# A change to a kernel

A Trainium2 kernel in raw Bass. Each change is traced through the code before it is run; then its result is given, and at the end why.

## The inputs

The reference program's inputs, by name, type and shape:

~~~text
x: float32 [8, 256, 512]
cond_2048: float32 [8, 512]
L0_cond_coupling: float32 [512, 512]
L0_cond_bias: float32 [512]
L0_ffn_gate_up_packed: int32 [2816, 64]
L0_ffn_gate_up_scales: float16 [4, 2816]
L0_ffn_down_packed: int32 [512, 176]
L0_ffn_down_scales: float16 [11, 512]
~~~

## The kernel

This version passes the check below.

~~~python
from contextlib import ExitStack
import numpy as np
import concourse.bass as bass
from concourse import mybir
F32 = mybir.dt.float32
F16 = mybir.dt.float16
I32 = mybir.dt.int32
ALU = mybir.AluOpType
ACT = mybir.ActivationFunctionType
AX = mybir.AxisListType
B, T, N = 8, 256, 512
I = 1408
P = 128
KT = N // P
HC = KT // 2
HB = HC * B
STEPS = 16
BLOCKS = T // STEPS
STAGES = 4 * STEPS
HS = STEPS // 2
TOK = STEPS * B
UNITS = I // P
UW = 2 * KT * P + N
DT, EPSILON, ALPHA, BETA, CLAMP = 0.01, 0.08, 0.7, 0.8, 20.0
S = 65536.0
CH = DT / 2
AH = CH * EPSILON
COEF = [CH, 2 * CH, CH / 3]
STAGE_COEF = [0, 0, 1, 2]
def linear_parts():
    r, p, q1, q2, q3, q4, one = np.eye(7)
    a, b = AH, BETA
    p2 = p + a * (q1 + ALPHA * one - b * p)
    p3 = p + a * (q2 + ALPHA * one - b * p2)
    p4 = p + 2 * a * (q3 + ALPHA * one - b * p3)
    p_next = (-p + p2 + 2 * p3 + p4 + a * (q4 + ALPHA * one - b * p4)) / 3
    return np.stack([q1 + CH * (r - p), q1 + CH * (r - p2), q1 + 2 * CH * (r - p3),
                     (-q1 + q2 + 2 * q3 + q4 + CH * (r - p4)) / 3, p_next])
LINEAR = linear_parts()
ROWS = len(LINEAR)
SUM_R_PARTS = (ROWS - 1) * KT
BY_R, BY_P, BY_Q1, BY_Q2, BY_Q3, BY_Q4, BY_ONE = range(7)
CUBE = [-COEF[STAGE_COEF[i]] / (3 * S * S) for i in range(4)]
SHIFT = [(COEF[STAGE_COEF[i]] + LINEAR[i, BY_Q1 + i]) / CUBE[i] for i in range(4)]
W_SCALE = 64.0
H_SCALE = 2.0 ** -9
Y_SCALE = W_SCALE * H_SCALE
UNPACK_BUFS = 3
FP4_BITS = 2.0 ** 14
EPS = 1e-6
FFN_FIRST = 2
GU_PARTS = 4
DOWN_PARTS = 4
DOWN_LAG = 5
START_LATE = 4
CATCH_UP = 6
def ffn_schedule(late, catch_up):
    gate_ups = [(u, j) for u in range(UNITS) for j in range(2 * GU_PARTS * KT)]
    downs = [(u, j) for u in range(UNITS) for j in range(2 * DOWN_PARTS)]
    down_cost = N // 2 // P
    even = (len(gate_ups) + down_cost * (len(downs) - 2 * DOWN_PARTS)) / STAGES
    at, done, budget, s = {}, {}, 0.0, FFN_FIRST
    while gate_ups or downs:
        if s >= FFN_FIRST + late + catch_up:
            budget += even
        elif s >= FFN_FIRST + late:
            budget += even * (late + catch_up) / catch_up
        while gate_ups or downs:
            down_now = downs and s >= done.get(downs[0][0], s) + DOWN_LAG
            if not (down_now or gate_ups) or budget < (down_cost if down_now else 1):
                break
            u, j = (downs if down_now else gate_ups).pop(0)
            at.setdefault(s, []).append(("down" if down_now else "gate_up", u, j))
            budget -= down_cost if down_now else 1
            if not down_now and j == 2 * GU_PARTS * KT - 1:
                done[u] = s
        s += 1
    return at, done
class Schedule:
    def __init__(self, late, catch_up):
        self.pe, gate_up = ffn_schedule(late, catch_up)
        self.silu = {s + 1: u for u, s in gate_up.items()}
        self.h32 = {s + 2: u for u, s in gate_up.items()}
        self.hh = {s + 3: u for u, s in gate_up.items()}
        self.hl = {s + 4: u for u, s in gate_up.items()}
        self.norm_sum = max(self.pe) + 1
        self.norm_root = self.norm_sum + 1
        busy = set(self.h32) | set(self.hl) | {s + STAGES for s in (*self.h32, *self.hl)}
        free = [s for s in range(self.norm_sum + 3, 2 * STAGES) if s not in busy]
        self.norm_out = {s: n for n, s in enumerate(free[:KT])}
        self.end = max(self.norm_out) + 1
    def rest(self):
        return [{s: x for s, x in part.items() if s >= STAGES} for part in
                (self.pe, self.silu, self.h32, self.hh, self.hl)] + [self.norm_sum]
SCHEDULE = Schedule(0, 0)
FIRST_SCHEDULE = Schedule(START_LATE, CATCH_UP)
assert FIRST_SCHEDULE.rest() == SCHEDULE.rest()
assert UNITS % 2 == 1
class Signals:
    def __init__(self, new, tag, parity):
        self.parity = parity
        made = []
        def sem(name):
            made.append(new(f"{name}_{tag}"))
            return made[-1]
        self.q_ready = sem("q_ready")
        self.tanh_hi = sem("tanh_hi")
        self.tanh_32 = sem("tanh_32")
        self.tanh_lo = sem("tanh_lo")
        self.products = sem("products")
        self.squared = sem("squared")
        self.cubed = sem("cubed")
        self.local_in = sem("local_in")
        self.clipped = sem("clipped")
        self.linear0 = sem("linear0")
        self.pool_local = sem("pool_local")
        self.pool_link = sem("pool_link")
        self.p_ready = sem("p_ready")
        self.sum_r_ready = sem("sum_r_ready")
        self.drive_lo = sem("drive_lo")
        self.drive_hi = sem("drive_hi")
        self.xh_ready = sem("xh_ready")
        self.xl_ready = sem("xl_ready")
        self.gu_ready = sem("gu_ready")
        self.silu_ready = sem("silu_ready")
        self.h32_ready = sem("h32_ready")
        self.hh_ready = sem("hh_ready")
        self.hl_ready = sem("hl_ready")
        self.down_done = sem("down_done")
        self.sumsq_ready = sem("sumsq_ready")
        self.rinv_ready = sem("rinv_ready")
        self.out_ready = sem("out_ready")
        self.xres_in = sem("xres_in")
        self.osb_free = sem("osb_free")
        self.range = range(made[0].num, made[-1].num + 1)
        assert len(self.range) == len(made)
def program(nc, x, drive, cond_t, coupling_t, bias_t, packed, scales, out):
    ctx = ExitStack()
    def sb(name, shape, dt=F32):
        return ctx.enter_context(nc.sbuf_tensor(name, shape, dt))
    def sem(name):
        return ctx.enter_context(nc.semaphore(name))
    with ctx:
        coup = sb("coup", [P, KT, N])
        wscan = sb("wscan", [P, 3, 2, KT, N], F16)
        hist = sb("hist", [P, KT, STEPS, B])
        q_raw = sb("q_raw", [P, KT, B])
        q_stage = [sb(f"q_stage{i}", [P, KT, B]) for i in (2, 3, 4)]
        p_state = sb("p_state", [P, KT, B])
        p_term = sb("p_term", [P, KT, B])
        p_sum = sb("p_sum", [P, KT, B])
        th = [sb(f"th{i}", [P, KT, 2, B], F16) for i in range(2)]
        t32 = sb("t32", [P, KT, B])
        q_sq = sb("q_sq", [P, KT, B])
        q_cub = sb("q_cub", [P, KT, B])
        by = {n: sb(f"by_{n}", [P, ROWS, KT, B]) for n in ("p", "q1", "q2", "q3")}
        constant = sb("constant", [P, ROWS, KT])
        term = sb("term", [P, ROWS, KT, B])
        sum_r = sb("sum_r", [P, STEPS, ROWS, KT, B])
        linear0 = sb("linear0", [P, KT, B])
        sum_p = sb("sum_p", [P, ROWS, KT, B])
        sum_q1 = sb("sum_q1", [P, ROWS, KT, B])
        sum_q2 = sb("sum_q2", [P, ROWS, KT, B])
        sum_q3 = sb("sum_q3", [P, ROWS, KT, B])
        bias = sb("bias", [P, KT])
        dr = sb("dr", [P, STEPS, KT, B])
        wffn = sb("wffn", [P, UNITS, 2, UW], F16)
        raw = [sb(f"raw{i}", [P, UW], I32) for i in range(UNPACK_BUFS)]
        sc = [sb(f"sc{i}", [P, UW], F16) for i in range(UNPACK_BUFS)]
        nib = [sb(f"nib{i}", [P, UW], I32) for i in range(2)]
        w32 = [sb(f"w32_{i}", [P, UW]) for i in range(UNPACK_BUFS)]
        shift = sb("shift", [P, 1], I32)
        xh = [sb(f"xh{i}", [P, KT, TOK], F16) for i in range(2)]
        xl = [sb(f"xl{i}", [P, KT, TOK], F16) for i in range(2)]
        silu = [sb(f"silu{i}", [P, TOK]) for i in range(2)]
        h32 = [sb(f"h32_{i}", [P, TOK]) for i in range(2)]
        hh = [sb(f"hh{i}", [P, TOK], F16) for i in range(2)]
        hl = [sb(f"hl{i}", [P, TOK], F16) for i in range(2)]
        junk = sb("junk", [P, N])
        sumsq = sb("sumsq", [P, 1])
        meansq = sb("meansq", [P, 1])
        rinv = sb("rinv", [P, 1])
        mhalf = sb("mhalf", [P, 1])
        xres = sb("xres", [P, N])
        osb = sb("osb", [P, N])
        APART = 256
        scan_ps = ctx.enter_context(nc.psum_tensor("scan_ps", [P, 6 * APART], F32))
        gu_ps = [ctx.enter_context(nc.psum_tensor(f"gu_ps{i}", [P, 512], F32)) for i in range(2)]
        y_ps = [ctx.enter_context(nc.psum_tensor(f"y_ps{i}", [P, N], F32)) for i in range(2)]
        prod, three = [], []
        for half in range(2):
            own = scan_ps[:, half * 3 * APART:(half + 1) * 3 * APART].rearrange("p (k r) -> p k r", k=3)[:, :, 0:HB]
            prod.append(own[:, half:half + 2])
            three.append(own.rearrange("p k (c b) -> p c b k", b=B))
        local_ps = scan_ps[:, 2 * APART:4 * APART].rearrange("p (h r) -> p h r", h=2)[:, :, 0:HB]
        def halves(tile):
            return tile.rearrange("p (h c) b -> p h (c b)", h=2)
        scan_in = sem("scan_in")
        loaded = sem("loaded")
        coup_in = sem("coup_in")
        raw_in = [sem(f"raw_in{i}") for i in range(UNPACK_BUFS)]
        iota_done = sem("iota_done")
        setup_link = sem("setup_link")
        constants = sem("constants")
        coup_hi = sem("coup_hi")
        sums_set = sem("sums_set")
        dq_w32 = sem("dq_w32")
        dq_hi = sem("dq_hi")
        dq_lo = sem("dq_lo")
        stored = sem("stored")
        signals = [Signals(sem, "even", 0), Signals(sem, "odd", 1)]
        def wait_unit(engine, name, f, g, u):
            if u >= 2:
                engine.wait_ge(name(f), u - 1)
            elif g:
                engine.wait_ge(name(g), UNITS - 1 + u)
        def gate_up(pe, f, g, u, j):
            b = (u + f.parity) % 2
            half, r = divmod(j, GU_PARTS * KT)
            kt, which = divmod(r, GU_PARTS)
            part, tokens = ((0, xh), (0, xl), (1, xh), (1, xl))[which]
            col = (half * KT + kt) * P
            if j == 0:
                wait_unit(pe, lambda s: s.h32_ready, f, g, u)
            if u == 0 and half == 0 and which == 0:
                pe.wait_ge(f.xl_ready, kt + 1)
            i = nc.tensor.matmul(gu_ps[b][:, half * P:(half + 1) * P], wffn[:, u, part, col:col + P],
                                 tokens[f.parity][:, kt, :], start=(r == 0), stop=(r == GU_PARTS * KT - 1))
            if j == 2 * GU_PARTS * KT - 1:
                i.then_inc(f.gu_ready, 1)
        def down(pe, f, u, j):
            b = (u + f.parity) % 2
            if j == 0:
                pe.wait_ge(f.hl_ready, u + 1)
            which, half = divmod(j, 2)
            part, h = ((0, hh), (0, hl), (1, hh), (1, hl))[which]
            cols = slice(half * N // 2, (half + 1) * N // 2)
            i = nc.tensor.matmul(y_ps[f.parity][:, cols], h[b][:, :], wffn[:, u, part, 2 * KT * P:][:, cols],
                                 start=(u == 0 and j == 0), stop=(u == UNITS - 1 and which == DOWN_PARTS - 1),
                                 skip_group_check=True)
            if j == 2 * DOWN_PARTS - 1:
                i.then_inc(f.down_done, 1)
        def ffn_silu(act, f, g, u):
            b = (u + f.parity) % 2
            act.wait_ge(f.gu_ready, u + 1)
            wait_unit(act, lambda s: s.h32_ready, f, g, u)
            nc.scalar.activation(silu[b][:, :], gu_ps[b][:, 0:P], ACT.Silu,
                                 scale=1.0 / W_SCALE).then_inc(f.silu_ready, 1)
        def ffn_h32(dve, f, g, u):
            b = (u + f.parity) % 2
            dve.wait_ge(f.silu_ready, u + 1)
            wait_unit(dve, lambda s: s.hl_ready, f, g, u)
            nc.vector.scalar_tensor_tensor(h32[b][:, :], gu_ps[b][:, P:2 * P], H_SCALE / W_SCALE,
                                           silu[b][:, :], ALU.mult, ALU.mult).then_inc(f.h32_ready, 1)
        def ffn_hh(act, f, g, u):
            b = (u + f.parity) % 2
            act.wait_ge(f.h32_ready, u + 1)
            wait_unit(act, lambda s: s.down_done, f, g, u)
            nc.scalar.activation(hh[b][:, :], h32[b][:, :], ACT.Copy).then_inc(f.hh_ready, 1)
        def ffn_hl(dve, f, u):
            b = (u + f.parity) % 2
            dve.wait_ge(f.hh_ready, u + 1)
            nc.vector.tensor_tensor(hl[b][:, :], h32[b][:, :], hh[b][:, :], ALU.subtract).then_inc(f.hl_ready, 1)
        def hist_high(act, f, c):
            nc.scalar.activation(xh[f.parity][:, c, :], hist[:, c].rearrange("p t b -> p (t b)"), ACT.Copy,
                                 scale=1.0 / S).then_inc(f.xh_ready, 1)
        def hist_low(dve, f, c):
            dve.wait_ge(f.xh_ready, c + 1)
            nc.vector.scalar_tensor_tensor(xl[f.parity][:, c, :], hist[:, c].rearrange("p t b -> p (t b)"), 1.0 / S,
                                           xh[f.parity][:, c, :], ALU.mult, ALU.subtract).then_inc(f.xl_ready, 1)
        def norm_sum(act, f):
            act.wait_ge(f.down_done, UNITS)
            nc.scalar.activation(junk[:, :], y_ps[f.parity][:, :], ACT.Square,
                                 accum_out=sumsq[:, 0:1]).then_inc(f.sumsq_ready, 1)
        def norm_root(pool, f):
            pool.wait_ge(f.sumsq_ready, 1)
            nc.gpsimd.tensor_scalar(meansq[:, :], sumsq[:, :], 1.0 / N, EPS * Y_SCALE * Y_SCALE,
                                    ALU.mult, ALU.add).then_inc(f.rinv_ready, 1)
            pool.wait_ge(f.rinv_ready, 1)
            nc.gpsimd.tensor_tensor(rinv[:, :], meansq[:, :], mhalf[:, :], ALU.pow).then_inc(f.rinv_ready, 1)
        def norm_out(dve, f, n):
            if n == 0:
                dve.wait_ge(f.rinv_ready, 2)
                dve.wait_ge(f.xres_in, 16)
                dve.wait_ge(f.osb_free, 1)
            c = slice(n * P, (n + 1) * P)
            nc.vector.scalar_tensor_tensor(osb[:, c], y_ps[f.parity][:, c], rinv[:, 0:1], xres[:, c],
                                           ALU.mult, ALU.add).then_inc(f.out_ready, 1)
        def act_ffn(act, plan, f, g, s):
            if s in plan.silu:
                ffn_silu(act, f, g, plan.silu[s])
            if s in plan.hh:
                ffn_hh(act, f, g, plan.hh[s])
            if s == plan.norm_sum:
                norm_sum(act, f)
        def dve_ffn(dve, plan, f, g, s):
            if s in plan.h32:
                ffn_h32(dve, f, g, plan.h32[s])
            if s in plan.hl:
                ffn_hl(dve, f, plan.hl[s])
            if s in plan.norm_out:
                norm_out(dve, f, plan.norm_out[s])
        def pe_ffn(pe, plan, f, g, s):
            for kind, u, j in plan.pe.get(s, []):
                if kind == "gate_up":
                    gate_up(pe, f, g, u, j)
                else:
                    down(pe, f, u, j)
        def sum_drive(n, half, done):
            row, c = divmod(n, KT)
            steps = slice(half * HS, (half + 1) * HS)
            nc.scalar.activation(sum_r[:, steps, row, c, :], dr[:, steps, c, :], ACT.Identity,
                                 bias=constant[:, row, c:c + 1],
                                 scale=float(LINEAR[row, BY_R] * S)).then_inc(done, 1)
        def sp_store(sp, f, k):
            sp.wait_ge(f.out_ready, KT)
            sp.dma_start(x_rows(out, k), osb[:, :]).then_inc(stored, 16)
            sp.wait_ge(stored, 16)
            sp.sem_inc(stored, -16)
        def sp_residual(sp, f, k):
            sp.sem_inc(f.osb_free, 1)
            sp.dma_start(xres[:, :], x_rows(x, k)).then_inc(f.xres_in, 16)
        def x_rows(ap, k):
            return ap.rearrange("b (k t) n -> k t b n", t=STEPS)[k]
        with nc.Block() as block:
            @block.sync
            def _(sp):
                def load_unit(u):
                    b = u % UNPACK_BUFS
                    if u >= UNPACK_BUFS:
                        sp.wait_ge(dq_w32, u - UNPACK_BUFS + 1)
                    words = packed[u].unsqueeze(1)
                    sp.dma_start(raw[b][:, :], words.to_broadcast([P // 8, 8, UW])).then_inc(raw_in[b], 16)
                    sp.dma_start(sc[b][:, :], scales[u:u + 1, :].to_broadcast([P, UW])).then_inc(raw_in[b], 16)
                sp.dma_start(q_raw[:, :, :], cond_t).then_inc(scan_in, 16)
                sp.dma_start(bias[:, :], bias_t).then_inc(scan_in, 16)
                load_unit(0)
                for half in range(2):
                    sp.dma_start(dr[:, half * HS:(half + 1) * HS], drive[half]).then_inc(loaded, 16)
                load_unit(1)
                load_unit(2)
                sp.dma_start(coup[:, :, :], coupling_t).then_inc(coup_in, 16)
                for u in range(3, UNITS):
                    load_unit(u)
                sp.wait_ge(loaded, 32)
            @block.gpsimd
            def _(pool):
                nc.gpsimd.iota(shift[:, :], [[0, 1]], base=P - 1, channel_multiplier=-1).then_inc(iota_done, 1)
                for name, column in (("p", BY_P), ("q1", BY_Q1), ("q2", BY_Q2), ("q3", BY_Q3)):
                    for row in range(1, ROWS):
                        nc.gpsimd.memset(by[name][:, row], float(LINEAR[row, column]))
                nc.gpsimd.memset(mhalf[:, :], -0.5)
                for u in range(UNITS):
                    pool.wait_ge(dq_hi, u + 1)
                    nc.gpsimd.tensor_tensor(wffn[:, u, 1, :], w32[u % UNPACK_BUFS][:, :], wffn[:, u, 0, :],
                                            ALU.subtract).then_inc(dq_lo, 1)
            @block.scalar
            def _(act):
                nc.scalar.preload_act_table(ACT.Silu)
                act.wait_ge(loaded, 32)
                act.wait_ge(constants, ROWS)
                for n in range(SUM_R_PARTS):
                    sum_drive(n, 0, sums_set)
                for u in range(UNITS):
                    act.wait_ge(dq_w32, u + 1)
                    nc.scalar.activation(wffn[:, u, 0, :], w32[u % UNPACK_BUFS][:, :], ACT.Copy).then_inc(dq_hi, 1)
                    if u == 1:
                        act.wait_ge(coup_in, 16)
                        for n, coef in enumerate(COEF):
                            nc.scalar.activation(wscan[:, n, 0], coup[:, :, :], ACT.Copy,
                                                 scale=coef * S).then_inc(coup_hi, 1)
            @block.vector
            def _(dve):
                count = [0]
                def link(ins):
                    count[0] += 1
                    ins.then_inc(setup_link, 1)
                    dve.wait_ge(setup_link, count[0])
                dve.wait_ge(scan_in, 32)
                nc.vector.tensor_scalar(p_state[:, :, :], q_raw[:, :, :], S, None, ALU.mult)
                nc.vector.tensor_scalar(hist[:, :, STEPS - 1, :], q_raw[:, :, :], S, None, ALU.mult)
                for row in range(ROWS):
                    nc.vector.tensor_scalar(constant[:, row], bias[:, :], float(LINEAR[row, BY_R] * S),
                                            float(LINEAR[row, BY_ONE] * S), ALU.mult, ALU.add).then_inc(constants, 1)
                dve.wait_ge(constants, ROWS)
                for c in range(KT):
                    wide = constant[:, ROWS - 1, c:c + 1].unsqueeze(2).to_broadcast([P, STEPS, B])
                    nc.vector.tensor_copy(sum_r[:, :, ROWS - 1, c, :], wide)
                dve.wait_ge(iota_done, 1)
                link(nc.vector.tensor_scalar(shift[:, :], shift[:, :], 7, 2, ALU.bitwise_and,
                                             ALU.logical_shift_left))
                link(nc.vector.tensor_copy(q_raw[:, :, :], hist[:, :, STEPS - 1, :]))
                def unpack(u):
                    b = u % UNPACK_BUFS
                    bits = nib[u % 2]
                    dve.wait_ge(raw_in[b], 32 * (u // UNPACK_BUFS + 1))
                    link(nc.vector.tensor_scalar(bits[:, :], raw[b][:, :], shift[:, 0:1], -(1 << 28),
                                                 ALU.logical_shift_left, ALU.bitwise_and))
                    link(nc.vector.tensor_scalar(bits[:, :], bits[:, :], 3, 0x8E000000 - (1 << 32),
                                                 ALU.arith_shift_right, ALU.bitwise_and))
                    fp4 = bits[:, :].bitcast(F16).rearrange("p (n two) -> p n two", two=2)[:, :, 1]
                    if u >= UNPACK_BUFS:
                        dve.wait_ge(dq_lo, u - UNPACK_BUFS + 1)
                    nc.vector.scalar_tensor_tensor(w32[b][:, :], fp4, FP4_BITS * W_SCALE, sc[b][:, :],
                                                   ALU.mult, ALU.mult).then_inc(dq_w32, 1)
                for u in range(UNPACK_BUFS + 1):
                    unpack(u)
                dve.wait_ge(sums_set, SUM_R_PARTS)
                nc.vector.scalar_tensor_tensor(linear0[:, :, :], p_state[:, :, :], float(LINEAR[0, BY_P]),
                                               sum_r[:, 0, 0], ALU.mult, ALU.add)
                for n, coef in enumerate(COEF):
                    dve.wait_ge(coup_hi, n + 1)
                    nc.vector.scalar_tensor_tensor(wscan[:, n, 1], coup[:, :, :], coef * S, wscan[:, n, 0],
                                                   ALU.mult, ALU.subtract)
                for u in range(UNPACK_BUFS + 1, UNITS):
                    unpack(u)
        def jobs(now, before, ffn, rest, s):
            here = []
            if rest and STAGES + s < SCHEDULE.end:
                here.append((SCHEDULE, before, now, STAGES + s))
            if ffn:
                here.append((SCHEDULE, now, before, s) if rest else (FIRST_SCHEDULE, now, None, s))
            return here
        def sp_block(sp, k, now, before, ffn, rest):
            if before:
                sp.wait_ge(before.sum_r_ready, 2 * SUM_R_PARTS)
            sp.dma_start(dr[:, 0:HS], drive[2 * k + 2]).then_inc(now.drive_lo, 16)
            if rest:
                sp_store(sp, before, k - 2)
            if ffn:
                sp_residual(sp, now, k - 1)
            sp.wait_ge(now.sum_r_ready, SUM_R_PARTS)
            sp.dma_start(dr[:, HS:STEPS], drive[2 * k + 3]).then_inc(now.drive_hi, 16)
        def pe_block(pe, now, before, ffn, rest):
            def couple(s, part, k_half, n_half, tanh_parts=2):
                w, t_in = STAGE_COEF[s % 4], th[s % 2]
                for c in range(HC):
                    for kt in range(k_half * HC, (k_half + 1) * HC):
                        cols = slice((n_half * HC + c) * P, (n_half * HC + c + 1) * P)
                        to = prod[n_half][:, :, c * B:(c + 1) * B]
                        first = part == 1 and k_half == 0 and c == 0 and kt == 0
                        last = part == 0 and k_half == 1 and c == HC - 1 and kt == KT - 1
                        both = tanh_parts == 2
                        i = nc.tensor.matmul(to if both else to[:, 0], wscan[:, w, part, kt, cols],
                                             t_in[:, kt, :, :] if both else t_in[:, kt, 0, :],
                                             start=first, stop=last, skip_group_check=True)
                return i
            for s in range(STAGES):
                pe.wait_ge(now.tanh_hi, 2 * s + 1)
                couple(s, 1, 0, 0, 1)
                if s:
                    pe.wait_ge(now.q_ready, 2 * s)
                elif before:
                    pe.wait_ge(before.q_ready, 2 * STAGES)
                couple(s, 1, 0, 1, 1)
                pe.wait_ge(now.tanh_hi, 2 * s + 2)
                couple(s, 1, 1, 0, 1)
                pe.wait_ge(now.tanh_lo, 2 * s + 1)
                couple(s, 0, 0, 0)
                couple(s, 0, 0, 1)
                pe.wait_ge(now.tanh_lo, 2 * s + 2)
                couple(s, 0, 1, 0).then_inc(now.products, 1)
                couple(s, 1, 1, 1)
                couple(s, 0, 1, 1).then_inc(now.products, 1)
                for job in jobs(now, before, ffn, rest, s):
                    pe_ffn(pe, *job)
        def act_block(act, now, before, ffn, rest):
            for s in range(STAGES):
                q = q_raw if s % 4 == 0 else q_stage[s % 4 - 1]
                for half in range(2):
                    c = slice(half * HC, (half + 1) * HC)
                    if s:
                        act.wait_ge(now.q_ready, 2 * s - 1 + half)
                    elif before:
                        act.wait_ge(before.q_ready, 2 * STAGES - 1 + half)
                    nc.scalar.activation(th[s % 2][:, c, 0, :], q[:, c, :], ACT.Tanh,
                                         scale=1.0 / S).then_inc(now.tanh_hi, 1)
                    nc.scalar.activation(t32[:, c, :], q[:, c, :], ACT.Tanh,
                                         scale=1.0 / S).then_inc(now.tanh_32, 1)
                if ffn and s in (1, 2):
                    act.wait_ge(before.clipped, STEPS)
                    for c in range((s - 1) * HC, s * HC):
                        hist_high(act, now, c)
                if s == 1 and before:
                    act.wait_ge(before.drive_hi, 16)
                if s == 2 * SUM_R_PARTS:
                    act.wait_ge(now.drive_lo, 16)
                if s < 2 * SUM_R_PARTS and s % 2 == 1:
                    sum_drive(s // 2, 1, now.sum_r_ready)
                if s >= 2 * SUM_R_PARTS and s % 2 == 0:
                    sum_drive(s // 2 - SUM_R_PARTS, 0, now.sum_r_ready)
                for job in jobs(now, before, ffn, rest, s):
                    act_ffn(act, *job)
        def dve_block(dve, now, before, ffn, rest):
            linear = [linear0[:, :, :], sum_q1[:, 1], sum_q2[:, 2], sum_q3[:, 3]]
            for s in range(STAGES):
                t, i = divmod(s, 4)
                q = hist[:, :, (t - 1) % STEPS, :] if i == 0 else q_stage[i - 1][:, :, :]
                q_next = q_raw if i == 3 else q_stage[i]
                def square():
                    if i:
                        dve.wait_ge(now.q_ready, 2 * s)
                    elif t:
                        dve.wait_ge(now.clipped, t)
                    elif before:
                        dve.wait_ge(before.clipped, STEPS)
                    nc.vector.tensor_tensor(q_sq[:, :, :], q, q, ALU.mult).then_inc(now.squared, 1)
                def cube():
                    dve.wait_ge(now.squared, s + 1)
                    nc.vector.scalar_tensor_tensor(q_cub[:, :, :], q_sq[:, :, :], SHIFT[i], q,
                                                   ALU.add, ALU.mult).then_inc(now.cubed, 1)
                def low_part(half):
                    c = slice(half * HC, (half + 1) * HC)
                    dve.wait_ge(now.tanh_32, 2 * s + 1 + half)
                    nc.vector.tensor_tensor(th[s % 2][:, c, 1, :], t32[:, c, :], th[s % 2][:, c, 0, :],
                                            ALU.subtract).then_inc(now.tanh_lo, 1)
                if i:
                    square()
                    low_part(0)
                    cube()
                    low_part(1)
                else:
                    low_part(0)
                    square()
                    low_part(1)
                    cube()
                dve.wait_ge(now.cubed, s + 1)
                if i:
                    dve.wait_ge(now.pool_local, 3 * t + i)
                elif t:
                    dve.wait_ge(now.linear0, t)
                elif before:
                    dve.wait_ge(before.linear0, STEPS)
                nc.vector.scalar_tensor_tensor(local_ps, halves(q_cub[:, :, :]), CUBE[i], halves(linear[i]),
                                               ALU.mult, ALU.add).then_inc(now.local_in, 1)
                for job in jobs(now, before, ffn, rest, s):
                    dve_ffn(dve, *job)
                if ffn and s in (1, 2):
                    for c in range((s - 1) * HC, s * HC):
                        hist_low(dve, now, c)
                for half in range(2):
                    if half == 0 and i == 0:
                        dve.wait_ge(now.local_in, s + 1)
                    dve.wait_ge(now.products, 2 * s + 1 + half)
                    if half == 0 and i:
                        dve.wait_ge(now.local_in, s + 1)
                    nc.vector.tensor_reduce(q_next[:, half * HC:(half + 1) * HC, :], three[half], AX.X,
                                            ALU.add).then_inc(now.q_ready, 1)
                if i == 3:
                    dve.wait_ge(now.p_ready, t + 1)
                    if t + 1 == HS:
                        dve.wait_ge(now.sum_r_ready, SUM_R_PARTS)
                    if t + 1 == STEPS:
                        dve.wait_ge(now.sum_r_ready, 2 * SUM_R_PARTS)
                    nc.vector.scalar_tensor_tensor(linear0[:, :, :], p_state[:, :, :], float(LINEAR[0, BY_P]),
                                                   sum_r[:, (t + 1) % STEPS, 0], ALU.mult,
                                                   ALU.add).then_inc(now.linear0, 1)
                    dve.wait_ge(now.q_ready, 2 * s + 2)
                    if ffn and t == 0:
                        dve.wait_ge(now.xl_ready, KT)
                    nc.vector.tensor_scalar(hist[:, :, t, :], q_raw[:, :, :], -CLAMP * S, CLAMP * S,
                                            ALU.max, ALU.min).then_inc(now.clipped, 1)
        def pool_block(pool, now, before, ffn, rest):
            links, locals_done = [0], [0]
            def link(ins):
                links[0] += 1
                ins.then_inc(now.pool_link, 1)
                pool.wait_ge(now.pool_link, links[0])
            def to_dve(ins):
                locals_done[0] += 1
                ins.then_inc(now.pool_local, 1)
                pool.wait_ge(now.pool_local, locals_done[0])
            def add_times(to, x, name, base, first, signal):
                rows = slice(first, ROWS)
                wide = x.unsqueeze(1).to_broadcast([P, ROWS - first, KT, B])
                link(nc.gpsimd.tensor_tensor(term[:, rows], wide, by[name][:, rows], ALU.mult))
                signal(nc.gpsimd.tensor_tensor(to[:, rows], term[:, rows], base[:, rows], ALU.add))
            def ffn_part(s):
                for plan, f, _, at in jobs(now, before, ffn, rest, s):
                    if at == plan.norm_root:
                        norm_root(pool, f)
            for t in range(STEPS):
                if t == 0 and before:
                    pool.wait_ge(before.sum_r_ready, 2 * SUM_R_PARTS)
                if t == HS:
                    pool.wait_ge(now.sum_r_ready, SUM_R_PARTS)
                add_times(sum_p, p_state[:, :, :], "p", sum_r[:, t], 1, link)
                ffn_part(4 * t)
                if t:
                    pool.wait_ge(now.clipped, t)
                elif before:
                    pool.wait_ge(before.clipped, STEPS)
                add_times(sum_q1, hist[:, :, (t - 1) % STEPS, :], "q1", sum_p, 1, to_dve)
                ffn_part(4 * t + 1)
                pool.wait_ge(now.q_ready, 8 * t + 2)
                add_times(sum_q2, q_stage[0][:, :, :], "q2", sum_q1, 2, to_dve)
                ffn_part(4 * t + 2)
                pool.wait_ge(now.q_ready, 8 * t + 4)
                add_times(sum_q3, q_stage[1][:, :, :], "q3", sum_q2, 3, to_dve)
                ffn_part(4 * t + 3)
                pool.wait_ge(now.q_ready, 8 * t + 6)
                link(nc.gpsimd.tensor_scalar(p_term[:, :, :], q_stage[2][:, :, :], float(LINEAR[4, BY_Q4]), None,
                                             ALU.mult))
                link(nc.gpsimd.tensor_tensor(p_sum[:, :, :], p_term[:, :, :], sum_q3[:, 4], ALU.add))
                nc.gpsimd.tensor_scalar(p_state[:, :, :], p_sum[:, :, :], -CLAMP * S, CLAMP * S,
                                        ALU.max, ALU.min).then_inc(now.p_ready, 1)
                pool.wait_ge(now.p_ready, t + 1)
                if t == HS and before:
                    pool.wait_ge(now.xres_in, 16)
                    pool.wait_ge(now.down_done, 2)
                    pool.wait_ge(now.drive_lo, 16)
                    if rest:
                        pool.wait_ge(before.out_ready, KT)
                    nc.gpsimd.sem_clear(before.range)
        def sp_tail(sp, now, before):
            sp_store(sp, before, BLOCKS - 2)
            sp_residual(sp, now, BLOCKS - 1)
            sp_store(sp, now, BLOCKS - 1)
            sp.wait_ge(before.drive_hi, 16)
        def pe_tail(pe, now, before):
            for s in range(STAGES, SCHEDULE.end):
                pe_ffn(pe, SCHEDULE, before, now, s)
            for s in range(SCHEDULE.end):
                pe_ffn(pe, SCHEDULE, now, before, s)
        def act_tail(act, now, before):
            act.wait_ge(before.clipped, STEPS)
            for c in range(KT):
                hist_high(act, now, c)
            for s in range(STAGES, SCHEDULE.end):
                act_ffn(act, SCHEDULE, before, now, s)
            for s in range(SCHEDULE.end):
                act_ffn(act, SCHEDULE, now, before, s)
        def dve_tail(dve, now, before):
            for c in range(KT):
                hist_low(dve, now, c)
            for s in range(STAGES, SCHEDULE.end):
                dve_ffn(dve, SCHEDULE, before, now, s)
            for s in range(SCHEDULE.end):
                dve_ffn(dve, SCHEDULE, now, before, s)
        def pool_tail(pool, now, before):
            norm_root(pool, before)
            norm_root(pool, now)
        even, odd = signals
        with nc.Block() as block:
            @block.sync
            def _(sp):
                sp_block(sp, 0, even, None, ffn=False, rest=False)
                sp_block(sp, 1, odd, even, ffn=True, rest=False)
                with sp.Fori(1, BLOCKS // 2) as pair:
                    sp_block(sp, 2 * pair, even, odd, ffn=True, rest=True)
                    sp_block(sp, 2 * pair + 1, odd, even, ffn=True, rest=True)
                sp_tail(sp, even, odd)
            @block.tensor
            def _(pe):
                pe_block(pe, even, None, ffn=False, rest=False)
                pe_block(pe, odd, even, ffn=True, rest=False)
                with pe.Fori(1, BLOCKS // 2):
                    pe_block(pe, even, odd, ffn=True, rest=True)
                    pe_block(pe, odd, even, ffn=True, rest=True)
                pe_tail(pe, even, odd)
            @block.scalar
            def _(act):
                act_block(act, even, None, ffn=False, rest=False)
                act_block(act, odd, even, ffn=True, rest=False)
                with act.Fori(1, BLOCKS // 2):
                    act_block(act, even, odd, ffn=True, rest=True)
                    act_block(act, odd, even, ffn=True, rest=True)
                act_tail(act, even, odd)
            @block.vector
            def _(dve):
                dve_block(dve, even, None, ffn=False, rest=False)
                dve_block(dve, odd, even, ffn=True, rest=False)
                with dve.Fori(1, BLOCKS // 2):
                    dve_block(dve, even, odd, ffn=True, rest=True)
                    dve_block(dve, odd, even, ffn=True, rest=True)
                dve_tail(dve, even, odd)
            @block.gpsimd
            def _(pool):
                pool_block(pool, even, None, ffn=False, rest=False)
                pool_block(pool, odd, even, ffn=True, rest=False)
                with pool.Fori(1, BLOCKS // 2):
                    pool_block(pool, even, odd, ffn=True, rest=True)
                    pool_block(pool, odd, even, ffn=True, rest=True)
                pool_tail(pool, even, odd)
def kernel(x, cond_2048, L0_cond_coupling, L0_cond_bias, L0_ffn_gate_up_packed, L0_ffn_gate_up_scales,
           L0_ffn_down_packed, L0_ffn_down_scales):
    import concourse.bacc as bacc
    from concourse.bass_utils import run_bass_kernel_spmd
    x = np.asarray(x)
    drive = x.reshape(B, 2 * BLOCKS, HS, KT, P).transpose(1, 4, 2, 3, 0)
    drive = np.concatenate([drive, drive[-2:]])
    gu = np.asarray(L0_ffn_gate_up_packed).reshape(2, UNITS, P, KT, P // 8).transpose(1, 4, 0, 3, 2)
    dn = np.asarray(L0_ffn_down_packed).reshape(N, UNITS, P // 8).transpose(1, 2, 0)
    packed = np.concatenate([gu.reshape(UNITS, P // 8, 2 * KT * P), dn], axis=2)
    gus = np.asarray(L0_ffn_gate_up_scales).reshape(KT, 2, UNITS, P).transpose(2, 1, 0, 3)
    scales = np.concatenate([gus.reshape(UNITS, 2 * KT * P), np.asarray(L0_ffn_down_scales)], axis=1)
    arrays = {
        "x": x,
        "drive": drive,
        "cond_t": np.asarray(cond_2048).reshape(B, KT, P).transpose(2, 1, 0),
        "coupling_t": np.asarray(L0_cond_coupling).reshape(N, KT, P).transpose(2, 1, 0),
        "bias_t": np.asarray(L0_cond_bias).reshape(KT, P).T,
        "packed": packed,
        "scales": scales,
    }
    arrays = {name: np.ascontiguousarray(a) for name, a in arrays.items()}
    nc = bacc.Bacc("TRN2", target_bir_lowering=False, num_devices=1)
    args = [nc.dram_tensor(name, a.shape, mybir.dt.from_np(a.dtype), kind="ExternalInput").ap()
            for name, a in arrays.items()]
    out = nc.dram_tensor("out", (B, T, N), F32, kind="ExternalOutput").ap()
    program(nc, *args, out)
    r = run_bass_kernel_spmd(nc, [arrays], core_ids=[0])
    return r.results[0]["out"]
~~~

## The check

Each version is built for the chip and then run in the instruction-level simulator with its race detector on. The run must end, and the outputs must be finite and agree with the reference within bounds. A version can fail by a data race, a semaphore race, a deadlock, NaN or inf, wrong values, a read of memory that it has not written, or a refusal by the build. The simulator fills memory that was never written with NaN and refuses most reads of bytes that still belong to an earlier tile.

## Change 1, to the kernel above

~~~diff
--- before.py
+++ after.py
@@ -150,7 +150,6 @@
         p_term = sb("p_term", [P, KT, B])
         p_sum = sb("p_sum", [P, KT, B])
         th = [sb(f"th{i}", [P, KT, 2, B], F16) for i in range(2)]
-        t32 = sb("t32", [P, KT, B])
         q_sq = sb("q_sq", [P, KT, B])
         q_cub = sb("q_cub", [P, KT, B])
         by = {n: sb(f"by_{n}", [P, ROWS, KT, B]) for n in ("p", "q1", "q2", "q3")}
@@ -186,6 +185,7 @@
         APART = 256
         scan_ps = ctx.enter_context(nc.psum_tensor("scan_ps", [P, 6 * APART], F32))
         gu_ps = [ctx.enter_context(nc.psum_tensor(f"gu_ps{i}", [P, 512], F32)) for i in range(2)]
+        t32 = ctx.enter_context(nc.psum_tensor("t32", [P, KT, B], F32))
         y_ps = [ctx.enter_context(nc.psum_tensor(f"y_ps{i}", [P, N], F32)) for i in range(2)]
         prod, three = [], []
         for half in range(2):
~~~

### Trace

1. Hunk 1 removes the SBUF tensor `t32` ([P, KT, B] fp32, 4×8×4 = 128 bytes per partition). Hunk 2 makes a PSUM tensor under the same name and shape, allocated after `gu_ps` and before `y_ps`. No semaphore, index or instruction changes. The accesses are the ACT write in `act_block` and the DVE read in `low_part`.

2. PSUM space. `scan_ps` is 1536 fp32 = 6144 bytes, banks 0-2. `gu_ps` takes two full banks, 3 and 4. `t32` starts at byte 10240, the start of bank 5. `y_ps` needs 2×2048 bytes. The sum is 6144+4096+128+4096 = 14464 bytes, or exactly 8 banks if `t32` is padded to one. Both totals fit in 16384.

3. Does `y_ps` still sit inside banks? With padding it is in banks 6 and 7. Without padding `y_ps0` starts at 10368, and its second half of 256 columns covers 11392 to 12416, across the boundary at 12288. A matmul output must stay in one bank, so that would be a bad operand. The raw allocator's padding is not in the printed lines, so this stays open and carries only part of the weight.

4. Operand legality. `nc.scalar.activation(t32[:, c, :], ...)` writes fp32, and the Trainium skill's PSUM page allows ScalarE to write 4-byte dtypes there. `low_part` is a `tensor_tensor` with `t32` in PSUM and `th[s % 2][:, c, 0, :]` in SBUF, so only one tensor input is in PSUM; the fp16 output is in SBUF. GpSimd and DMA never name `t32`. All of this is legal.

5. Initialised before read? `dve.wait_ge(now.tanh_32, 2 * s + 1 + half)` stands before each read. At s=0, half 0 needs 1 and half 1 needs 2; ACT increments after each half's write. No byte is read unwritten.

6. Write after read across stages. ACT's write of half 0 at stage s+1 waits for `q_ready` ≥ 2(s+1)-1 = 2s+1. The DVE's reduction that raises it also waits on `products` ≥ 2s+1, and PE reaches that only after `tanh_lo` ≥ 2s+2, raised by completion of both `low_part` calls. At s=0 PE needs `tanh_lo` 2, at s=31 it needs 64, and at s=63 it needs 128. Across the block edge `before.q_ready` ≥ 127 does the same work. Bytes are therefore safe between stages.

7. Within one stage, can the two engines be on the bank together? Both halves of `t32` lie in one 2 KiB bank over all 128 partitions: half 0 in its first 64 bytes, half 1 in the next 64. At s=0 ACT issues tanh into `th` half 0, `t32` half 0 (tanh_32=1), `th` half 1, `t32` half 1 (tanh_32=2). The DVE reads half 0 once tanh_32 ≥ 1. ACT's write of half 1 waits for nothing the DVE does after that point: at s=0 of the first block it has no wait, and otherwise its last wait is `q_ready` ≥ 2s (or `before.q_ready` ≥ 128), raised before the DVE's `low_part(0)` of stage s.

8. Does another semaphore order them? `low_part(0)` raises `tanh_lo` to 2s+1, awaited by PE alone. ACT awaits no `tanh_lo`, `squared` or `cubed` anywhere. So the DVE read of half 0 and the ACT write of half 1 are unordered, in the same bank and the same quadrants. The Trainium skill's PSUM page says that ACT against DVE on one bank and quadrant collides even at disjoint columns, and that the hardware does not arbitrate. In SBUF these disjoint bytes were harmless.

9. Does the rest of the kernel keep that rule, so that the fault is new? `local_ps` occupies columns 512-1023, bank 1; `prod[0]` is in bank 0 and `prod[1]` at columns 1024-1535 in bank 2, so PE avoids bank 1. The reads of `gu_ps[b]` by ACT and DVE are chained by `silu_ready`, and those of `y_ps` by `sumsq_ready` and `rinv_ready`. The pair in step 7 has no such chain.

10. Deadlock and values. No wait or count changes, and fp32 in PSUM keeps the same numbers, so neither offers an earlier fault.

11. Ranking: the unordered ACT write and DVE read in `t32`'s bank occur from the first stage of the first block and hold under either allocation. The bank-crossing `y_ps` would be met earlier, at the build, but depends on unseen allocator behaviour. The forecast is a PSUM bank conflict reported as a data race.

Verdict before the run: it fails with a data race (chance of passing: 6 in 100).

### Result

The version failed with a data race.

~~~text
PsumBankConflict: PSUM bank conflict (core 0): DVE READ(t32) and the earlier Activation WRITE(t32) both use PSUM bank 5, partitions 0-31, and nothing orders them: the earlier instruction is Activation instruction #34 and engine DVE is only synchronized with Activation instructions through #32.
Prior Instruction I-11739 : ACT Activation out=[dt.float32@t32_set+16:[[32, 128], [1, 16]]] in=[dt.float32@q_raw_set+16:[[32, 128], [1, 16]], 0, 0.0000152587890625, 0] func=ActivationFunctionType.Tanh  update:S[tanh_32_even]++1
Current Instruction I-13706 : DVE TensorTensor wait:S[tanh_32_even]>=1 out=[dt.float16@th0_set+8:[[64, 128], [16, 2], [1, 8]]] in=[dt.float32@t32_set:[[32, 128], [1, 16]], dt.float16@th0_set:[[64, 128], [16, 2], [1, 8]]] op=AluOpType.subtract  update:S[tanh_lo_even]++1
~~~

## Trying a fix

Steps 7 and 8 found this fault. The DVE TensorTensor I-13706 waits for `tanh_32_even` >= 1, while Activation I-11739, writing `t32_set+16`, raises that semaphore afterwards. Both use bank 5. `low_part(0)` must wait for both halves' writes, since PSUM has no bank to spare.

~~~diff
--- before.py
+++ after.py
@@ -186,6 +186,6 @@
         scan_ps = ctx.enter_context(nc.psum_tensor("scan_ps", [P, 6 * APART], F32))
         gu_ps = [ctx.enter_context(nc.psum_tensor(f"gu_ps{i}", [P, 512], F32)) for i in range(2)]
+        y_ps = [ctx.enter_context(nc.psum_tensor(f"y_ps{i}", [P, N], F32)) for i in range(2)]
         t32 = ctx.enter_context(nc.psum_tensor("t32", [P, KT, B], F32))
-        y_ps = [ctx.enter_context(nc.psum_tensor(f"y_ps{i}", [P, N], F32)) for i in range(2)]
         prod, three = [], []
         for half in range(2):
@@ -512,5 +512,5 @@
                 def low_part(half):
                     c = slice(half * HC, (half + 1) * HC)
-                    dve.wait_ge(now.tanh_32, 2 * s + 1 + half)
+                    dve.wait_ge(now.tanh_32, 2 * s + 2)
                     nc.vector.tensor_tensor(th[s % 2][:, c, 1, :], t32[:, c, :], th[s % 2][:, c, 0, :],
                                             ALU.subtract).then_inc(now.tanh_lo, 1)
~~~

Both reads of stage s now follow both writes. ACT's next write needs `q_ready` >= 2s+1, which PE's wait for `tanh_lo` >= 2s+2 puts after both reads. ACT's second write of stage s needs no `low_part` of that stage, so no cycle forms. Allocating `t32` last keeps `y_ps` on whole banks with or without padding, within 16384 bytes. A bank conflict elsewhere that the first one hid is the remaining risk, and a small one. Chance of passing: 91 in 100.

The patched version passed the check.

The run confirms that the later wait and the new allocation order pass together; the patched version was not run on a chip. The wait cures the fault and gives up the overlap of `low_part(0)` with ACT's half 1 tanh. "must wait" is too strong: ACT's half 1 write of `t32` could wait for `tanh_lo` at 2s+1 instead. The allocation swap was not tested alone, so its need is unproven.

## Why change 1 failed

The deciding rule is in the Trainium skill's PSUM page: two engines on one bank and quadrant must be ordered even at disjoint columns. Before the change `t32` was in SBUF, where the halves are disjoint bytes and no bank rule applies. A chip would be harmed too if the accesses overlap in time: the page measures a collision error and mostly wrong read data for ScalarE against VectorE. This kernel was not run on a chip.

The trace in hindsight. The forecast was right: step 7 found the unordered pair, and step 8 decided it by showing that ACT never awaits `tanh_lo`, `squared` or `cubed`. Step 3 left the allocator's padding open because those lines are not printed. The first run shows that the build did not refuse the kernel and that `t32` is in bank 5, which fits both layouts, so the padding stays unsettled. The possible second fault there, a `y_ps` output crossing a bank, cannot arise in the patched version, where `t32` follows `y_ps`.

To carry over. When a buffer shared by two engines moves from SBUF to PSUM, recheck every pair of their accesses by bank and quadrant. Waits that protect each half's bytes do not stop one engine from reading a half while the other writes its neighbour in the same bank.
